# A change to a kernel

A Trainium2 kernel in raw Bass. Each change is traced through the code before it is run; then its result is given, and at the end why.

## The inputs

From the reference program:

~~~python
kernel_name = 'mk_gnn_resnorm_d4_gnn_r32_69cb88'
~~~

The reference program's inputs, by name, type and shape:

~~~text
x: float32 [3125, 128]
src: int32 [103125]
dst: int32 [103125]
edge_weight: float32 [103125]
L0_gnn_weight: float32 [128, 128]
L0_gnn_b: float32 [128]
L1_gnn_W: float32 [128, 128]
L1_gnn_att_src: float32 [4, 32]
L1_gnn_att_dst: float32 [4, 32]
L1_gnn_gat_bias: float32 [128]
L1_gnn_skip_W: float32 [128, 128]
L1_gnn_skip_b: float32 [128]
L1_gnn_ln_g: float32 [128]
L1_gnn_ln_b: float32 [128]
L2_gnn_Wq: float32 [128, 128]
L2_gnn_Wk: float32 [128, 128]
L2_gnn_Wv: float32 [128, 128]
L2_gnn_Wo: float32 [128, 128]
L3_gnn_w1_l: float32 [128, 256]
L3_gnn_w1_r: float32 [128, 256]
L3_gnn_b1: float32 [256]
L3_gnn_w2_l: float32 [256, 128]
L3_gnn_w2_r: float32 [256, 128]
L3_gnn_b2: float32 [128]
~~~

## The kernel

This version passes the check below. Parts that the changes do not touch are left out, as marked.

~~~python
from contextlib import ExitStack
import concourse.bass as bass
from concourse import mybir
F32 = mybir.dt.float32
BF16 = mybir.dt.bfloat16
I32 = mybir.dt.int32
I16 = mybir.dt.int16
ALU = mybir.AluOpType
ACT = mybir.ActivationFunctionType
AX_X = mybir.AxisListType.X
P = 128
N = 3125
D = 128
E = 103125
NT = -(-N // P)
NP = NT * P
REST = N - (NT - 1) * P
BANK = 512
CW = 400
NCW = NP // CW
HALF = NP // 2
HB = NCW // 2
UN = 5
HEADS = 4
PAIR = 64
C = D // HEADS
# ... lines 27 to 49 left out
EPS_LN = 1e-5
# ... lines 51 to 58 left out
        self.L0_gnn_weight = ins["L0_gnn_weight"]
        self.L0_gnn_b = ins["L0_gnn_b"]
        self.L1_gnn_W = ins["L1_gnn_W"]
        self.L1_gnn_att_src = ins["L1_gnn_att_src"]
        self.L1_gnn_att_dst = ins["L1_gnn_att_dst"]
# ... lines 64 to 78 left out
class NormBuffers:
    def __init__(self, sb, layer):
        self.s6 = sb(f"{layer}_ln_s6", [P, NT, 6])
        self.mean = sb(f"{layer}_ln_mean", [P, NT])
        self.dif = sb(f"{layer}_ln_dif", [P, NT])
        self.var = sb(f"{layer}_ln_var", [P, NT])
        self.root = sb(f"{layer}_ln_root", [P, NT])
def edge_tables(nc, k):
    with ExitStack() as ctx:
        def sb(name, shape, dt=F32):
            return ctx.enter_context(nc.sbuf_tensor(name, shape, dt))
        def sem(name):
            return ctx.enter_context(nc.semaphore(name))
# ... lines 92 to 95 left out
        pair = sb("pair", [P, ECT, P, 2])
# ... lines 97 to 104 left out
        ones = sb("ones", [P, P])
# ... lines 106 to 117 left out
        own = sb("own", [P, WT, 2 * P])
# ... lines 119 to 125 left out
        end = sb("end", [P, WT])
        crowd = sb("crowd", [P, WT])
        first = sb("first", [P, WT])
        more = sb("more", [P, WT])
        past = sb("past", [P, WT])
        before = sb("before", [P, WT])
        nought = sb("nought", [P, 2 * (NP - ROWS) * NP // P])
        ps = ctx.enter_context(nc.psum_tensor("ps_tab", [P, 8, BANK], F32))
# ... lines 134 to 141 left out
        block = ctx.enter_context(nc.Block())
# ... lines 143 to 147 left out
        BW = BT * P
# ... lines 149 to 219 left out
            def step(ins):
                count[0] += 1
                ins.then_inc(dve_done, 1)
                dve.wait_ge(dve_done, count[0])
# ... lines 224 to 365 left out
def build_matrices(nc, k):
    with ExitStack() as ctx:
        def sb(name, shape, dt=F32):
            return ctx.enter_context(nc.sbuf_tensor(name, shape, dt))
        def sem(name):
            return ctx.enter_context(nc.semaphore(name))
# ... lines 372 to 375 left out
        ps = ctx.enter_context(nc.psum_tensor("bm_ps", [P, 8, BANK], F32))
        used, lows, made, copied, redo_step, redo_made, redo_used, redo_copied, redo_stored = map(
            sem, ("bm_used", "bm_lows", "bm_made", "bm_copied", "bm_redo_step", "bm_redo_made", "bm_redo_used",
                  "bm_redo_copied", "bm_redo_stored"))
        stored = [[sem(f"bm_stored{s}{h}") for h in range(2)] for s in range(2)]
        block = ctx.enter_context(nc.Block())
        WHY = "the tables' ranges lie inside the columns"
        BANKS = 4
        PER_BANK = LW // BANKS
# ... lines 385 to 387 left out
        MOST = LAPS * LW * NCH
# ... lines 389 to 517 left out
def tile_columns(t, width=D, per_bank=4):
    return t // per_bank, (t % per_bank) * width
def flat(ps, columns=NP):
    return ps[:, :, :].rearrange("p b c -> p (b c)")[:, 0:columns]
def tiles_of(ps):
    return flat(ps).rearrange("p (t d) -> p t d", d=D)
def project(pe, ps, left, weights):
    for t in range(NT):
        b, c = tile_columns(t)
        for n, (lt, w) in enumerate(zip(left, weights)):
            last = pe.matmul(ps[:, b, c:c + D], lt[:, t * P:(t + 1) * P], w, start=n == 0, stop=True,
                             skip_group_check=n > 0)
    return last
def turn(pe, ps, nodes, ident):
    for t in range(NT):
        b, c = tile_columns(t)
        last = pe.transpose(ps[:, b, c:c + P], nodes[:, t, :], ident)
    return last
# ... lines 536 to 538 left out
        last = pe.transpose(ps[:, b, c:c + P], feats[:, t * P:(t + 1) * P], ident)
# ... lines 540 to 545 left out
        self.eng, self.sem, self.n = eng, sem, 0
    def step(self, ins):
        self.n += 1
        ins.then_inc(self.sem, 1)
        self.eng.wait_ge(self.sem, self.n)
def normalise(dve, ch, b, src, dst, var_ready, root_ready, n):
    for t in range(NT):
        last = dve.bn_stats(b.s6[:, t, :], src[:, t, :])
# ... lines 554 to 560 left out
    dve.tensor_scalar(b.var[:], b.var[:], 1.0 / D, EPS_LN, ALU.mult, ALU.add).then_inc(var_ready, 1)
    dve.wait_ge(root_ready, 2 * n - 1)
    ch.step(dve.reciprocal(b.root[:], b.root[:]))
    ch.step(dve.scalar_tensor_tensor(b.mean[:], b.mean[:], -1.0, b.root[:], ALU.mult, ALU.mult))
    dve.sem_inc(var_ready, 1)
    wide = [P, SPLIT, D]
    src, dst = src[:, 0:SPLIT], dst[:, 0:SPLIT]
    ch.step(dve.tensor_tensor(dst, src, b.root[:, 0:SPLIT].unsqueeze(2).to_broadcast(wide), ALU.mult))
    ch.step(dve.tensor_tensor(dst, dst, b.mean[:, 0:SPLIT].unsqueeze(2).to_broadcast(wide), ALU.add))
    dve.wait_ge(root_ready, 2 * n)
def normalise_rest(act, b, src, dst, var_ready, root_ready, n):
    act.wait_ge(var_ready, 2 * n - 1)
    act.activation(b.root[:], b.var[:], ACT.Sqrt).then_inc(root_ready, 1)
    act.wait_ge(var_ready, 2 * n)
# ... lines 575 to 619 stand in the diff
    rows = matrix.rearrange("(t p) c -> t p c", p=P)
    with sp.Fori(0, NT // UN) as lap:
        for u in range(UN):
            t = lap * UN + u
# ... lines 624 to 635 stand in the diff
def mean_over_edges(nc, k, name, nodes, out_t, inv_deg, load_inv):
    with ExitStack() as ctx:
        def sem(what):
            return ctx.enter_context(nc.semaphore(f"{name}_{what}"))
        ring = ctx.enter_context(nc.sbuf_tensor(f"{name}_ring", [P, UN, NP], F32))
        left = ctx.enter_context(nc.sbuf_tensor(f"{name}_left", [P, UN, D], F32))
        counts = ctx.enter_context(nc.sbuf_tensor(f"{name}_counts", [P, UN, NP], BF16))
        parts = ctx.enter_context(nc.sbuf_tensor(f"{name}_parts", [P, UN, PARTS, D], BF16))
        ps = ctx.enter_context(nc.psum_tensor(f"{name}_ps", [P, 8, BANK], F32))
        loaded = [sem(f"loaded{u}") for u in range(UN)]
        left_ready, used, inv_in = sem("left_ready"), sem("used"), sem("inv_in")
        opened = sem("opened")
        rounded = sem("rounded")
        split = sem("split")
        block = ctx.enter_context(nc.Block())
# ... lines 651 to 657 left out
        def _(sp):
            load_tiles(sp, k.count_sr, ring, used, loaded)
            if load_inv:
                sp.dma_start(inv_deg[:], k.inv_deg_d.partition_broadcast(P)).then_inc(inv_in, 16)
        @block.gpsimd
        def _(pool):
            with pool.Fori(0, NT // UN) as lap:
                for u in range(UN):
# ... lines 666 to 669 left out
                    own = ring[:, u, bass.ds(t * P, P)]
# ... lines 671 to 695 left out
        def _(dve):
            def few():
                with dve.Fori(0, NT // UN) as lap:
                    for u in range(UN):
                        t = lap * UN + u
                        dve.wait_ge(left_ready, t + 1)
                        for i in range(PARTS):
                            dve.tensor_copy(parts[:, u, i, :], left[:, u, :]).then_inc(split, 1)
# ... lines 704 to 709 left out
                        dve.tensor_copy(counts[:, u, :], ring[:, u, :]).then_inc(rounded, 1)
# ... lines 711 to 713 left out
            dve.wait_ge(used, UN + NT)
            if load_inv:
# ... lines 716 to 812 stand in the diff
        def sem(name):
            return ctx.enter_context(nc.semaphore(name))
        TWO = 2
        WIDE = TWO * P
        SUPERS = -(-NT // TWO)
        LAST = SUPERS - 1
        RINGS = 6
        BLOCKS = 2
        PIECES = -(-NT // BLOCKS)
# ... lines 822 to 827 stand in the diff
        src_rows = sb("gr_src_rows", [P, HEADS, NP])
# ... lines 829 to 835 stand in the diff
        floor_u = sb("gr_floor_u", [P, HEADS, TWO])
        lift_u = sb("gr_lift_u", [P, HEADS, TWO])
        out_t = sb("gr_out_t", [P, P])
# ... lines 839 to 844 stand in the diff
         held_sp) = map(
            sem, ("gr_set_up", "gr_looped", "gr_masked", "gr_bests", "gr_small", "gr_ranged", "gr_turned", "gr_raised",
                  "gr_weighed", "gr_summed", "gr_drained", "gr_joined", "gr_kept", "gr_turned_n", "gr_taken_n",
                  "gr_stored", "gr_held", "gr_opened", "gr_levelled", "gr_held_sp"))
        node_stored = [sem(f"gr_node_stored{i}") for i in range(TWO)]
        block = ctx.enter_context(nc.Block())
        counts_out = k.count_sr.rearrange("(b p) c -> p b c", p=P)
        both = k.ident[0:ROWS, :].rearrange("p (q c) -> p q c", c=PAIR)[:, :, 0:C + 1]
        def need(eng, what, value):
            if not isinstance(value, int) or value > 0:
                eng.wait_ge(what, value)
        def is_super(g, which):
            return isinstance(g, int) and g == which
# ... lines 858 to 861 left out
        def each_super(eng, work):
            work(0)
            with eng.Fori(1, LAST - 1) as g:
                work(g)
            work(LAST - 1)
            work(LAST)
# ... lines 868 to 874 left out
        def _(sp):
# ... lines 876 to 882 left out
            def super_tile(g):
# ... lines 884 to 887 left out
                if not is_super(g, LAST):
                    for j in range(width(g + 1)):
                        load(g + 1, j)
                hold(sp, taken_n, counts_done(g), held_sp)
                w = width(g) * P
# ... lines 893 to 898 stand in the diff
            store_node(LAST, HEADS - 1)
            sp.wait_ge(stored, SUPERS * 16)
            for i in range(TWO):
                sp.wait_ge(node_stored[i], SUPERS * TWO * 16)
# ... lines 903 to 917 stand in the diff
                    pe.wait_ge(ranged, u + 1)
                    need(pe, raised, u * PIECES)
# ... lines 920 to 930 left out
            def turn_counts(g, part):
                first, blocks = ((0, CUT), (CUT, CUT), (2 * CUT, 1))[part]
# ... lines 933 to 976 left out
            def super_tile(g):
                for h in range(HEADS):
# ... lines 979 to 986 left out
                    if h == HEADS - 1 and not is_super(g, LAST):
# ... lines 988 to 990 left out
                    if before:
                        join(g0, h0)
# ... lines 993 to 1012 stand in the diff
                gather_chunk(LAST, HEADS - 1, i)
            join(LAST, HEADS - 1)
        @block.scalar
        def _(act):
            def mask(g, j):
                act.wait_ge(looped, g * TWO + (j + 1))
                need(act, bests, g * (2 * HEADS) - (1 - j))
                act.activation(closed[:, j], count[:, j], ACT.Relu, scale=-BIG, bias=big[:]).then_inc(masked, 1)
# ... lines 1021 to 1050 left out
            def super_tile(g):
                for h in range(HEADS):
# ... lines 1053 to 1061 left out
                    if h == 1 and not is_super(g, LAST):
                        for j in range(width(g + 1)):
                            mask(g + 1, j)
                    if h == HEADS - 1 and not is_super(g, LAST):
# ... lines 1066 to 1092 stand in the diff
                hold(dve, masked, g * TWO + (j + 1), held)
                done = g * (2 * HEADS) + (width(g) * h + j)
                if not isinstance(done, int) or done:
                    hold(dve, bests, done, held)
                n = columns(g)
                dve.tensor_tensor_reduce(out=unread[:, 0:n], in0=src_rows[:, h, 0:n],
                                         in1=closed[:, j, 0:n], scale=1.0, scalar=FLOOR, op0=ALU.subtract, op1=ALU.max,
                                         accum_out=best_u[:, h % TWO, j:j + 1]).then_inc(bests, 1)
            def level(g, pair):
                w = width(g)
                hs = slice(TWO * pair, TWO * pair + TWO)
                at = bass.ds(g * TWO, w)
                a_d8 = cols[:, HEADS + TWO * pair:HEADS + TWO * pair + TWO, at]
# ... lines 1106 to 1111 stand in the diff
                dve.scalar_tensor_tensor(top, top, 0.2, top, ALU.mult, ALU.max).then_inc(small, 1)
                dve.wait_ge(small, done + 2)
                dve.scalar_tensor_tensor(floor_u[:, hs, 0:w], top, -1.25, a_d2, ALU.mult, ALU.add).then_inc(small, 1)
                dve.wait_ge(small, done + 3)
                dve.tensor_tensor(lift_u[:, hs, 0:w], floor_u[:, hs, 0:w], a_d8, ALU.add).then_inc(levelled, 1)
# ... lines 1117 to 1140 left out
            def super_tile(g):
                for h in range(HEADS):
# ... lines 1143 to 1148 left out
                    if g2 is not None:
                        best(g2, h2, 0)
                    weigh_first(g, h)
                    if g2 is not None:
                        if width(g2) > 1:
# ... lines 1154 to 1162 stand in the diff
def finish_gat(nc, k):
    with ExitStack() as ctx:
        def sb(name, shape, dt=F32):
            return ctx.enter_context(nc.sbuf_tensor(name, shape, dt))
        def sem(name):
            return ctx.enter_context(nc.semaphore(name))
        XT = sb("fg_xt", [P, NP])
        node = sb("fg_node", [P, HEADS, NT, C + 1])
        inv = sb("fg_inv", [P, HEADS * NT])
        T = sb("fg_t", [P, NT, D])
# ... lines 1173 to 1176 left out
        ps = ctx.enter_context(nc.psum_tensor("fg_ps", [P, 8, BANK], F32))
        loaded, turned, copied, projected, chain, var_ready, root_ready = map(
            sem, ("fg_loaded", "fg_turned", "fg_copied", "fg_projected", "fg_chain", "fg_var", "fg_root"))
        block = ctx.enter_context(nc.Block())
        @block.sync
        def _(sp):
            sp.dma_start(node[:].rearrange("p h t c -> p h (t c)"), k.node_d).then_inc(loaded, 16)
            sp.dma_start(w[:], k.L1_gnn_skip_W).then_inc(loaded, 16)
            for n, v in enumerate((k.L1_gnn_gat_bias, k.L1_gnn_skip_b, k.L1_gnn_ln_g, k.L1_gnn_ln_b)):
                sp.dma_start(vecs[:, n], v.partition_broadcast(P)).then_inc(loaded, 16)
        @block.tensor
        def _(pe):
            turn(pe, ps, k.X, k.ident[:]).then_inc(turned, 1)
            pe.wait_ge(copied, 1)
            pe.wait_ge(loaded, 96)
            project(pe, ps, [XT], [w[:]]).then_inc(projected, 1)
        @block.scalar
        def _(act):
            act.wait_ge(turned, 1)
            act.activation(XT[:], flat(ps), ACT.Copy).then_inc(copied, 1)
            normalise_rest(act, b, T, T, var_ready, root_ready, 1)
            normalise_rest(act, b, T, k.X, var_ready, root_ready, 2)
# ... lines 1199 to 1218 left out
def attention_project(nc, k, QN, KT):
    with ExitStack() as ctx:
        wq = ctx.enter_context(nc.sbuf_tensor("ap_wq", [D, D], F32))
        wk = ctx.enter_context(nc.sbuf_tensor("ap_wk", [D, D], F32))
        ps = ctx.enter_context(nc.psum_tensor("ap_ps", [P, 8, BANK], F32))
        loaded = ctx.enter_context(nc.semaphore("ap_loaded"))
        turned = ctx.enter_context(nc.semaphore("ap_turned"))
        flipped = ctx.enter_context(nc.semaphore("ap_flipped"))
        made = ctx.enter_context(nc.semaphore("ap_made"))
        copied = ctx.enter_context(nc.semaphore("ap_copied"))
        block = ctx.enter_context(nc.Block())
        @block.sync
        def _(sp):
            sp.dma_start(wq[:], k.L2_gnn_Wq).then_inc(loaded, 16)
            sp.dma_start(wk[:], k.L2_gnn_Wk).then_inc(loaded, 16)
# ... lines 1234 to 1253 left out
        def _(dve):
            dve.wait_ge(turned, 1)
            dve.tensor_copy(k.XT[:, 4 * BANK:NP], flat(ps)[:, 4 * BANK:NP]).then_inc(flipped, 1)
            for b in range(NCW):
                dve.wait_ge(made, NCW + b + 1)
                dve.tensor_copy(KT[:, b * CW:(b + 1) * CW], ps[:, b, 0:CW])
def attend_rows(nc, k, QN, KT, acc_t, z, deg):
    with ExitStack() as ctx:
        def sb(name, shape, dt=F32):
            return ctx.enter_context(nc.sbuf_tensor(name, shape, dt))
        def sem(name):
            return ctx.enter_context(nc.semaphore(name))
        RING = 4
        PIECES = ((4, 0, 4), (5, 4, 4), (6, 8, 4), (4, 12, 4), (5, 16, 4), (6, 20, 4), (4, 24, 1))
# ... lines 1268 to 1271 left out
        left = sb("ar_left", [P, RING, P])
# ... lines 1273 to 1279 left out
        ps = ctx.enter_context(nc.psum_tensor("ar_ps", [P, 8, BANK], F32))
        loaded = [sem(f"ar_loaded{u}") for u in range(RING)]
# ... lines 1282 to 1284 left out
        block = ctx.enter_context(nc.Block())
# ... lines 1286 to 1294 left out
        def _(sp):
            def load(t, u, lap):
                sp.wait_ge(weighed, t * 2 + 2)
                load_rows(sp, counts[:, u, :], k.count_rs, t).then_inc(loaded[u], 16)
            each_tile_of(sp, load)
        @block.gpsimd
        def _(pool):
            pool.memset(big[:], BIG).then_inc(big_set, 1)
            def copy(t, u, lap):
                pool.wait_ge(scored, t * 2 + 2)
                pool.tensor_copy(left[:, u, :], QN[:, bass.ds(t * P, P)]).then_inc(left_ready, 1)
            each_tile_of(pool, copy)
# ... lines 1307 to 1358 left out
            def mask(t, u, lap):
                act.wait_ge(loaded[u], lap * 16 + 16)
                act.wait_ge(bounds, t * 2 + 1)
                act.activation(closed[:, u % 2], counts[:, u, :], ACT.Relu, scale=-BIG, bias=big[:]).then_inc(masked, 1)
# ... lines 1363 to 1414 left out
            def measure(t, u):
                dve.tensor_reduce(deg[:, bass.ds(t, 1)], counts[:, u % RING, :], AX_X, ALU.add)
# ... lines 1417 to 1439 left out
        def sb(name, shape, dt=F32):
            return ctx.enter_context(nc.sbuf_tensor(name, shape, dt))
        def sem(name):
            return ctx.enter_context(nc.semaphore(name))
# ... lines 1444 to 1451 left out
        T = sb("fa_t", [P, NT, D])
        b = NormBuffers(sb, "att")
        ps = ctx.enter_context(nc.psum_tensor("fa_ps", [P, 8, BANK], F32))
        loaded, joined, copied, projected, chain, var_ready, root_ready, x_ready, x_turned = map(
            sem, ("fa_loaded", "fa_joined", "fa_copied", "fa_projected", "fa_chain", "fa_var", "fa_root", "fa_x",
                  "fa_turned"))
        deg_ready, deg_turned, deg_copied, stored = map(sem, ("fa_deg_ready", "fa_deg_turned", "fa_deg_copied",
                                                               "fa_stored"))
        block = ctx.enter_context(nc.Block())
        @block.sync
        def _(sp):
            sp.dma_start(wv[:], k.L2_gnn_Wv).then_inc(loaded, 16)
            sp.dma_start(wo[:], k.L2_gnn_Wo).then_inc(loaded, 16)
            sp.wait_ge(deg_copied, 1)
            sp.dma_start(k.inv_deg_d.rearrange("(t p) -> t p", p=P), inv_t[:]).then_inc(stored, 16)
            sp.wait_ge(stored, 16)
# ... lines 1468 to 1510 left out
        def sb(name, shape, dt=F32):
            return ctx.enter_context(nc.sbuf_tensor(name, shape, dt))
        def sem(name):
            return ctx.enter_context(nc.semaphore(name))
# ... lines 1515 to 1521 left out
        ps = ctx.enter_context(nc.psum_tensor("sh_ps", [P, 8, BANK], F32))
        loaded, made, hid, y_made, y_out, own_made = map(
            sem, ("sh_loaded", "sh_made", "sh_hid", "sh_y_made", "sh_y_out", "sh_own_made"))
        block = ctx.enter_context(nc.Block())
# ... lines 1526 to 1555 left out
        def _(dve):
            dve.wait_ge(y_made, 1)
            dve.tensor_copy(Y[:], tiles_of(ps)).then_inc(y_out, 1)
# ... lines 1559 to 1569 left out
        def sb(name, shape, dt=F32):
            return ctx.enter_context(nc.sbuf_tensor(name, shape, dt))
        def sem(name):
            return ctx.enter_context(nc.semaphore(name))
        T = sb("fs_t", [P, NT, D])
        b = NormBuffers(sb, "sage")
        ps = ctx.enter_context(nc.psum_tensor("fs_ps", [P, 8, BANK], F32))
        chain, z_ready, gated, turned, var_ready, root_ready, x_ready, stored = map(
            sem, ("fs_chain", "fs_z", "fs_gated", "fs_turned", "fs_var", "fs_root", "fs_x", "fs_stored"))
        block = ctx.enter_context(nc.Block())
# ... lines 1580 to 1588 left out
        def _(act):
            act.wait_ge(z_ready, 1)
            act.activation(agg[:], agg[:], ACT.Sigmoid).then_inc(gated, 1)
            normalise_rest(act, b, T, T, var_ready, root_ready, 1)
        @block.tensor
        def _(pe):
            pe.wait_ge(gated, 1)
            turn_back(pe, ps, agg, k.ident[:]).then_inc(turned, 1)
        @block.sync
        def _(sp):
            sp.wait_ge(x_ready, 1)
            sp.dma_start(k.out[0:(NT - 1) * P, :].rearrange("(t p) d -> p t d", p=P), T[:, 0:NT - 1, :]
                         ).then_inc(stored, 16)
            sp.dma_start(k.out[(NT - 1) * P:N, :], T[0:REST, NT - 1, :]).then_inc(stored, 16)
            sp.wait_ge(stored, 32)
# ... lines 1604 to 1608 left out
        def _(pool):
            pool.sem_clear(range(min(free), max(free) + 1))
def program(nc, ins, out):
    k = Kernel(ins, out)
    def dram(name, shape, dt=F32):
        return nc.dram_tensor(name, shape, dt, kind="Internal").ap()
# ... lines 1615 to 1620 left out
    k.weight_rs = by_part[1]
# ... lines 1622 to 1624 left out
    with ExitStack() as ctx:
        def sb(name, shape, dt=F32):
            return ctx.enter_context(nc.sbuf_tensor(name, shape, dt))
        k.X = sb("X", [P, NT, D])
        k.ident = sb("ident", [P, P])
        k.zeros = sb("zeros", [P, CW], BF16)
        with ExitStack() as edges:
            def esb(name, shape, dt=F32):
                return edges.enter_context(nc.sbuf_tensor(name, shape, dt))
            k.chunk_in = [ctx.enter_context(nc.semaphore(f"chunk_in{b}")) for b in range(BATCHES)]
            k.own_in = [ctx.enter_context(nc.semaphore(f"own_in{b}")) for b in range(BATCHES)]
# ... lines 1636 to 1644 left out
            edge_tables(nc, k)
            build_matrices(nc, k)
        deg = sb("deg", [P, NT])
# ... lines 1648 to 1661 stand in the diff
        with (nc.sbuf_tensor("QN", [P, NP], F32) as QN, nc.sbuf_tensor("KT", [P, NP], F32) as KT,
              nc.sbuf_tensor("acc_t", [P, NP], F32) as acc_t, nc.sbuf_tensor("att_z", [P, NT, 2], F32) as z):
# ... lines 1664 to 1667 left out
        with (nc.sbuf_tensor("inv_deg", [P, NP], F32) as inv_deg, nc.sbuf_tensor("Y", [P, NT, D], F32) as Y,
              nc.sbuf_tensor("own_t", [P, NP], F32) as own_t, nc.sbuf_tensor("agg3", [P, NP], F32) as agg):
# ... lines 1670 to 1692 left out
~~~

## The check

Each version is built for the chip and then run in the instruction-level simulator with its race detector on. The run must end, and the outputs must be finite and agree with the reference within bounds. A version can fail by a data race, a semaphore race, a deadlock, NaN or inf, wrong values, a read of memory that it has not written, or a refusal by the build. The simulator fills memory that was never written with NaN and refuses most reads of bytes that still belong to an earlier tile.

## Change 1, to the kernel above

~~~diff
--- before.py
+++ after.py
@@ -575,45 +575,6 @@
     for t in range(SPLIT, NT):
         last = act.activation(dst[:, t], src[:, t], ACT.Identity, scale=b.root[:, t:t + 1], bias=b.mean[:, t:t + 1])
     last.then_inc(root_ready, 1)
-def aggregate(nc, k, name, matrix, nodes, out_t):
-    with ExitStack() as ctx:
-        ring = ctx.enter_context(nc.sbuf_tensor(f"{name}_ring", [P, UN, NP], F32))
-        left = ctx.enter_context(nc.sbuf_tensor(f"{name}_left", [P, UN, D], F32))
-        ps = ctx.enter_context(nc.psum_tensor(f"{name}_ps", [P, 8, BANK], F32))
-        loaded = [ctx.enter_context(nc.semaphore(f"{name}_loaded{u}")) for u in range(UN)]
-        left_ready = ctx.enter_context(nc.semaphore(f"{name}_left_ready"))
-        used = ctx.enter_context(nc.semaphore(f"{name}_used"))
-        block = ctx.enter_context(nc.Block())
-        @block.sync
-        def _(sp):
-            with sp.Fori(0, NT // UN) as lap:
-                for u in range(UN):
-                    t = lap * UN + u
-                    sp.wait_ge(used, t + 1)
-                    load_rows(sp, ring[:, u, :], matrix, t).then_inc(loaded[u], 16)
-        @block.gpsimd
-        def _(pool):
-            copy_left(pool, nodes, left, used, left_ready)
-        @block.tensor
-        def _(pe):
-            open_sums(pe, k, ps)
-            pe.sem_inc(used, UN)
-            with pe.Fori(0, NT // UN) as lap:
-                for u in range(UN):
-                    pe.wait_ge(loaded[u], lap * 16 + 16)
-                    pe.wait_ge(left_ready, lap * UN + (u + 1))
-                    for b in range(NCW):
-                        last = pe.matmul(ps[:, b, 0:CW], left[:, u, :], ring[:, u, b * CW:(b + 1) * CW],
-                                         start=False, stop=True, skip_group_check=True)
-                    last.then_inc(used, 1)
-        @block.scalar
-        def _(act):
-            act.wait_ge(used, UN + NT)
-            act.activation(out_t[:, 0:HALF].rearrange("p (b c) -> p b c", c=CW), ps[:, 0:HB, 0:CW], ACT.Copy)
-        @block.vector
-        def _(dve):
-            dve.wait_ge(used, UN + NT)
-            dve.tensor_copy(out_t[:, HALF:NP].rearrange("p (b c) -> p b c", c=CW), ps[:, HB:NCW, 0:CW])
 def load_rows(sp, tile, matrix, t):
     return sp.dma_start(tile.rearrange("p (t h l) -> p t h l", t=1, l=SL), matrix[:, bass.ds(t, 1)])
 def load_tiles(sp, matrix, ring, used, loaded):
@@ -624,12 +585,6 @@
             sp.wait_ge(used, t + 1)
             sp.dma_start(ring[:, u, :].unsqueeze(1), rows[bass.ds(t, 1)].rearrange("t p c -> p t c")
                          ).then_inc(loaded[u], 16)
-def copy_left(pool, nodes, left, used, left_ready):
-    with pool.Fori(0, NT // UN) as lap:
-        for u in range(UN):
-            t = lap * UN + u
-            pool.wait_ge(used, t + 1)
-            pool.tensor_copy(left[:, u, :].unsqueeze(1), nodes[:, bass.ds(t, 1), :]).then_inc(left_ready, 1)
 def open_sums(pe, k, ps):
     for b in range(NCW):
         pe.matmul(ps[:, b, 0:CW], k.zeros[:, 0:P], k.zeros[:, 0:CW], start=True, stop=True)
@@ -716,97 +671,7 @@
                 dve.wait_ge(inv_in, 16)
             dve.tensor_tensor(out_t[:].rearrange("p (b c) -> p b c", c=CW), ps[:, :, 0:CW],
                               inv_deg[:].rearrange("p (b c) -> p b c", c=CW), ALU.mult)
-def finish_gcn(nc, k, agg):
-    with ExitStack() as ctx:
-        def sb(name, shape, dt=F32):
-            return ctx.enter_context(nc.sbuf_tensor(name, shape, dt))
-        def sem(name):
-            return ctx.enter_context(nc.semaphore(name))
-        w = sb("gcn_w", [D, D])
-        bias = sb("gcn_bias", [P, D])
-        T = sb("gcn_t", [P, NT, D])
-        b = NormBuffers(sb, "gcn")
-        ps = ctx.enter_context(nc.psum_tensor("gcn_ps", [P, 8, BANK], F32))
-        loaded, projected, chain, var_ready, root_ready, x_ready, x_turned = map(
-            sem, ("gcn_loaded", "gcn_projected", "gcn_chain", "gcn_var", "gcn_root", "gcn_x", "gcn_turned"))
-        block = ctx.enter_context(nc.Block())
-        @block.sync
-        def _(sp):
-            sp.dma_start(w[:], k.L0_gnn_weight).then_inc(loaded, 16)
-            sp.dma_start(bias[:], k.L0_gnn_b.partition_broadcast(P)).then_inc(loaded, 16)
-        @block.tensor
-        def _(pe):
-            pe.wait_ge(loaded, 32)
-            project(pe, ps, [agg], [w[:]]).then_inc(projected, 1)
-            pe.wait_ge(x_ready, 1)
-            turn(pe, ps, k.X, k.ident[:]).then_inc(x_turned, 1)
-        @block.vector
-        def _(dve):
-            ch = Chain(dve, chain)
-            dve.wait_ge(projected, 1)
-            ch.step(dve.tensor_tensor(T[:], tiles_of(ps), bias[:].unsqueeze(1).to_broadcast([P, NT, D]), ALU.add))
-            ch.step(dve.scalar_tensor_tensor(T[:], T[:], 0.0, k.X[:], ALU.max, ALU.add))
-            normalise(dve, ch, b, T[:], k.X[:], var_ready, root_ready, 1)
-            dve.sem_inc(x_ready, 1)
-        @block.scalar
-        def _(act):
-            normalise_rest(act, b, T, k.X, var_ready, root_ready, 1)
-            act.wait_ge(x_turned, 1)
-            act.activation(k.XT[:, 0:NP], flat(ps), ACT.Copy)
-def gat_project(nc, k, heads, cols, watt):
-    with ExitStack() as ctx:
-        def sb(name, shape, dt=F32):
-            return ctx.enter_context(nc.sbuf_tensor(name, shape, dt))
-        def sem(name):
-            return ctx.enter_context(nc.semaphore(name))
-        w = sb("gat_w", [D, D])
-        att = sb("gat_att", [P, 2, HEADS, C])
-        mixed = sb("gat_mixed", [P, 2, HEADS, C])
-        ps = ctx.enter_context(nc.psum_tensor("gatp_ps", [P, 8, BANK], F32))
-        loaded, ones, watt_ready, projected, copied = map(
-            sem, ("gp_loaded", "gp_ones", "gp_watt", "gp_projected", "gp_copied"))
-        chain = sem("gp_chain")
-        block = ctx.enter_context(nc.Block())
-        @block.sync
-        def _(sp):
-            sp.dma_start(w[:], k.L1_gnn_W).then_inc(loaded, 16)
-            for s, a in ((0, k.L1_gnn_att_src), (1, k.L1_gnn_att_dst)):
-                sp.dma_start(att[:, s].rearrange("p h c -> p (h c)"), a.rearrange("h c -> (h c)").partition_broadcast(P)
-                             ).then_inc(loaded, 16)
-        @block.gpsimd
-        def _(pool):
-            pool.memset(heads[:], 1.0).then_inc(ones, 1)
-        @block.tensor
-        def _(pe):
-            pe.wait_ge(loaded, 48)
-            project(pe, ps, [k.XT], [w[:]]).then_inc(projected, 1)
-            pe.wait_ge(watt_ready, 1)
-            for t in range(NT):
-                last = pe.matmul(ps[:, 7, t * 8:(t + 1) * 8], k.XT[:, t * P:(t + 1) * P], watt[:], start=True,
-                                 stop=True, skip_group_check=True)
-            last.then_inc(projected, 1)
-        @block.vector
-        def _(dve):
-            ch = Chain(dve, chain)
-            dve.wait_ge(loaded, 48)
-            for s in range(2):
-                ch.step(dve.tensor_tensor(mixed[:, s], w[:].rearrange("p (h c) -> p h c", c=C), att[:, s], ALU.mult))
-            dve.tensor_reduce(watt[:], mixed[:].rearrange("p s h c -> p (s h) c"), AX_X, ALU.add
-                              ).then_inc(watt_ready, 1)
-            dve.wait_ge(projected, 2)
-            parts = ps[:, 7, 0:8 * NT].rearrange("p (t k) -> p t k", k=2 * HEADS)
-            for n, (first, factor) in enumerate(((0, 0.2), (HEADS, 0.8), (HEADS, 0.2))):
-                last = dve.tensor_scalar(cols[:, n * HEADS:(n + 1) * HEADS].rearrange("p k t -> p t k"),
-                                         parts[:, :, first:first + HEADS], factor, None, ALU.mult)
-            last.then_inc(copied, 1)
-        @block.scalar
-        def _(act):
-            act.wait_ge(projected, 1)
-            act.wait_ge(ones, 1)
-            for h in range(HEADS):
-                last = act.activation(heads[:, h, :, 0:C], tiles_of(ps)[:, :, h * C:(h + 1) * C], ACT.Copy)
-            last.then_inc(copied, 1)
-def gat_rows(nc, k, heads, cols, watt, e):
+def gcn_gat_rows(nc, k, heads, cols, e):
     with ExitStack() as ctx:
         def sb(name, shape, dt=F32):
             return ctx.enter_context(nc.sbuf_tensor(name, shape, dt))
@@ -822,6 +687,12 @@
         CUT = RINGS * BLOCKS
         ROWS = PAIR + C + 1
         FLOOR = -1.0e29
+        WIDTH = D + 3 * HEADS
+        GROUPS = ((0, 12), (12, 20), (20, 25))
+        PLACES = (((0, 0, 3), (1, 3, 3), (2, 6, 3), (7, 9, 3)), ((0, 12, 3), (1, 15, 3), (2, 18, 2)),
+                  ((4, 20, 3), (5, 23, 2)))
+        PER_BANK = BANK // P
+        TURNS = NT // PER_BANK + 1
         count = sb("gr_count", [P, TWO, NP])
         closed = sb("gr_closed", [P, TWO, NP], BF16)
         big = sb("gr_big", [P, 1])
@@ -829,7 +700,22 @@
         count_t = sb("gr_count_t", [P, NT, WIDE])
         r = sb("gr_r", [P, TWO, NP])
         wide_watt = sb("gr_wide_watt", [P, HEADS, P])
-        XT = e[:].rearrange("p t c -> p (t c)")[:, 0:NP]
+        e_flat = e[:].rearrange("p t c -> p (t c)")
+        XT = e_flat[:, 0:NP]
+        HT = e_flat[:, NP:2 * NP]
+        agg = r[:, 0, :]
+        T = r[:, 1, :].rearrange("p (t d) -> p t d", d=D)
+        left = e_flat[:, 0:UN * D].rearrange("p (u d) -> p u d", d=D)
+        att = e_flat[:, UN * D:(UN + 2) * D].rearrange("p (s h c) -> p s h c", s=2, c=C)
+        mixed = e_flat[:, (UN + 2) * D:(UN + 4) * D].rearrange("p (s h c) -> p s h c", s=2, c=C)
+        ring = [src_rows[:, u, :] for u in range(HEADS)] + [
+            count_t[:].rearrange("p t c -> p (t c)")[:, 0:NP]]
+        gcn_w = sb("gr_gcn_w", [D, D])
+        gcn_bias = sb("gr_gcn_bias", [D, 1])
+        mixing = sb("gr_mixing", [D, WIDTH])
+        watt = sb("gr_watt", [P, 2 * HEADS])
+        eps = sb("gr_eps", [P, 1])
+        norm = NormBuffers(sb, "gcn")
         unread = sb("gr_unread", [P, NP], BF16)
         best_u = sb("gr_best_u", [P, TWO, TWO])
         peak = sb("gr_peak", [P, TWO, TWO])
@@ -839,6 +725,12 @@
         node = sb("gr_node", [P, TWO, TWO * (C + 1)])
         ps = ctx.enter_context(nc.psum_tensor("gr_ps", [P, 8, BANK], F32))
         spread, rows_made, rows_kept = map(sem, ("gr_spread", "gr_rows_made", "gr_rows_kept"))
+        gcn_in = [sem(f"gr_gcn_in{u}") for u in range(UN)]
+        (weights_in, gcn_left, gcn_used, sums_by_act, sums_by_dve, layered, rectified, turned_h, normed, var_ready,
+         root_ready, x_ready, x_turned, xt_out, headed, heads_out, cols_out, watt_step, padded) = map(
+            sem, ("gr_weights_in", "gr_gcn_left", "gr_gcn_used", "gr_sums_by_act", "gr_sums_by_dve", "gr_layered",
+                  "gr_rectified", "gr_turned_h", "gr_normed", "gr_var", "gr_root", "gr_x_ready", "gr_x_turned",
+                  "gr_xt_out", "gr_headed", "gr_heads_out", "gr_cols_out", "gr_watt_step", "gr_padded"))
         loaded = [sem(f"gr_loaded{j}") for j in range(TWO)]
         (set_up, looped, masked, bests, small, ranged, turned, raised, weighed, summed, drained, joined, kept, turned_n,
          taken_n, stored, held, opened, levelled,
@@ -893,6 +785,16 @@
                 sp.dma_start(counts_out[:, :, bass.ds(g * WIDE, w)], count_t[:, :, 0:w]).then_inc(stored, 16)
                 for h in range(HEADS - 1):
                     store_node(g, h)
+            sp.dma_start(gcn_w[:], k.L0_gnn_weight).then_inc(weights_in, 16)
+            sp.dma_start(gcn_bias[:], k.L0_gnn_b.rearrange("(p a) -> p a", a=1)).then_inc(weights_in, 16)
+            sp.dma_start(mixing[:, 0:D], k.L1_gnn_W).then_inc(weights_in, 16)
+            for s, a in ((0, k.L1_gnn_att_src), (1, k.L1_gnn_att_dst)):
+                sp.dma_start(att[:, s].rearrange("p h c -> p (h c)"), a.rearrange("h c -> (h c)").partition_broadcast(P)
+                             ).then_inc(weights_in, 16)
+            with sp.Fori(0, NT // UN) as lap:
+                for u in range(UN):
+                    sp.wait_ge(gcn_used, lap * UN + (u + 1))
+                    load_rows(sp, ring[u], k.weight_rs, lap * UN + u).then_inc(gcn_in[u], 16)
             load(0, 0)
             load(0, 1)
             each_super(sp, super_tile)
@@ -903,15 +805,62 @@
         @block.gpsimd
         def _(pool):
             pool.memset(big[:], BIG).then_inc(set_up, 1)
-            pool.memset(r[:, :, N:NP], 0.0).then_inc(set_up, 1)
+            pool.memset(eps[:], EPS_LN).then_inc(set_up, 1)
+            pool.memset(heads[:], 1.0).then_inc(set_up, 1)
+            with pool.Fori(0, NT // UN) as lap:
+                for u in range(UN):
+                    t = lap * UN + u
+                    pool.wait_ge(gcn_used, t + 1)
+                    pool.tensor_copy(left[:, u, :].unsqueeze(1), k.X[:, bass.ds(t, 1), :]).then_inc(gcn_left, 1)
             def super_tile(g):
                 for j in range(width(g)):
                     pool.wait_ge(loaded[j], g * 16 + 16)
                     own = count[:, j, bass.ds((g * TWO + j) * P, P)]
                     pool.tensor_tensor(own, own, k.ident[:], ALU.add).then_inc(looped, 1)
-            each_super(pool, super_tile)
+            super_tile(0)
+            pool.wait_ge(layered, NCW)
+            pool.wait_ge(x_ready, len(GROUPS))
+            pool.memset(r[:, :, N:NP], 0.0).then_inc(padded, 1)
+            with pool.Fori(1, LAST - 1) as g:
+                super_tile(g)
+            super_tile(LAST - 1)
+            super_tile(LAST)
         @block.tensor
         def _(pe):
+            def gcn_sums():
+                open_sums(pe, k, ps)
+                pe.sem_inc(gcn_used, UN)
+                with pe.Fori(0, NT // UN) as lap:
+                    for u in range(UN):
+                        pe.wait_ge(gcn_in[u], lap * 16 + 16)
+                        pe.wait_ge(gcn_left, lap * UN + (u + 1))
+                        for b in range(NCW):
+                            last = pe.matmul(ps[:, b, 0:CW], left[:, u, :], ring[u][:, b * CW:(b + 1) * CW],
+                                             start=False, stop=True, skip_group_check=True)
+                        last.then_inc(gcn_used, 1)
+            def gcn_layer(b):
+                pe.wait_ge(sums_by_dve if b // 2 % 2 else sums_by_act, b // 4 + 1)
+                pe.matmul(ps[:, b, 0:CW], gcn_w[:], agg[:, b * CW:(b + 1) * CW], start=True, stop=True
+                          ).then_inc(layered, 1)
+            def turn_h(j):
+                pe.wait_ge(rectified, min(NCW, -(-BANK * (j + 1) // CW)))
+                for t in range(PER_BANK * j, min(NT, PER_BANK * (j + 1))):
+                    last = pe.transpose(ps[:, j, t % PER_BANK * P:(t % PER_BANK + 1) * P], HT[:, t * P:(t + 1) * P],
+                                        k.ident[:])
+                last.then_inc(turned_h, 1)
+            def turn_x(n):
+                pe.wait_ge(x_ready, n + 1)
+                for t in range(*GROUPS[n]):
+                    b, c = tile_columns(t)
+                    last = pe.transpose(ps[:, b, c:c + P], k.X[:, t, :], k.ident[:])
+                last.then_inc(x_turned, 1)
+            def mix(n):
+                pe.wait_ge(xt_out, n + 1)
+                for b, first, tiles in PLACES[n]:
+                    for i in range(tiles):
+                        last = pe.matmul(ps[:, b, i * WIDTH:(i + 1) * WIDTH], XT[:, (first + i) * P:(first + i + 1) * P],
+                                         mixing[:], start=True, stop=True)
+                last.then_inc(headed, 1)
             def turn_piece(g, h, i):
                 u = g * HEADS + h
                 if i == 0:
@@ -993,20 +942,56 @@
                     if h == 0:
                         last_counts(g)
                     gather_first(g, h)
-            def source_rows(h):
+            def source_rows(h, half):
+                need(pe, rows_kept, 2 * h + half - 1)
+                for b in range(HB):
+                    c = half * HALF + b * CW
+                    last = pe.matmul(ps[:, half * HB + b, 0:CW], wide_watt[:, h, :], XT[:, c:c + CW], start=True,
+                                     stop=True)
+                last.then_inc(rows_made, 1)
+            gcn_sums()
+            pe.wait_ge(weights_in, 5 * 16)
+            for b in range(3):
+                gcn_layer(b)
+            turn_h(0)
+            gcn_layer(3)
+            turn_h(1)
+            gcn_layer(4)
+            turn_h(2)
+            gcn_layer(5)
+            gcn_layer(6)
+            turn_h(3)
+            gcn_layer(7)
+            for j in range(4, TURNS):
+                turn_h(j)
+            turn_x(0)
+            pe.wait_ge(spread, 1)
+            mix(0)
+            turn_x(1)
+            pe.wait_ge(xt_out, 2)
+            pe.wait_ge(heads_out, 1)
+            pe.wait_ge(cols_out, 1)
+            source_rows(0, 0)
+            turn_x(2)
+            pe.wait_ge(xt_out, 3)
+            source_rows(0, 1)
+            pe.wait_ge(rows_kept, 1)
+            mix(1)
+            pe.wait_ge(rows_kept, 2)
+            mix(2)
+            pe.wait_ge(heads_out, 2)
+            pe.wait_ge(cols_out, 2)
+            source_rows(1, 0)
+            pe.wait_ge(heads_out, 3)
+            pe.wait_ge(cols_out, 3)
+            source_rows(1, 1)
+            for h in range(2, HEADS):
                 for half in range(2):
-                    need(pe, rows_kept, 2 * h + half - 1)
-                    for b in range(HB):
-                        c = half * HALF + b * CW
-                        last = pe.matmul(ps[:, half * HB + b, 0:CW], wide_watt[:, h, :], XT[:, c:c + CW], start=True,
-                                         stop=True)
-                    last.then_inc(rows_made, 1)
-            pe.wait_ge(spread, 1)
-            for h in range(HEADS):
-                source_rows(h)
+                    source_rows(h, half)
             pe.wait_ge(rows_kept, 2 * HEADS)
             pe.matmul(ps[:, 7, 0:P], k.zeros[:, 0:P], k.zeros[:, 0:P], start=True, stop=True).then_inc(opened, 1)
-            pe.wait_ge(set_up, 2)
+            pe.wait_ge(set_up, 3)
+            pe.wait_ge(padded, 1)
             first_counts(0)
             each_super(pe, super_tile)
             for i in range(RINGS, PIECES):
@@ -1066,27 +1051,101 @@
                         take_counts(g + 1, 0)
                     if before:
                         keep(g0, h0)
-            act.wait_ge(set_up, 2)
+            def keep_rows(h, half):
+                act.wait_ge(rows_made, 2 * h + half + 1)
+                act.activation(src_rows[:, h, half * HALF:(half + 1) * HALF].rearrange("p (b c) -> p b c", c=CW),
+                               ps[:, half * HB:(half + 1) * HB, 0:CW], ACT.Copy).then_inc(rows_kept, 1)
+            def take_sums(piece):
+                cut = slice(2 * piece * CW, 2 * (piece + 1) * CW)
+                act.activation(agg[:, cut].rearrange("p (b c) -> p b c", c=CW), ps[:, 2 * piece:2 * piece + 2, 0:CW],
+                               ACT.Copy).then_inc(sums_by_act, 1)
+            def deviate(n):
+                tiles = slice(*GROUPS[n])
+                act.wait_ge(var_ready, n + 1)
+                act.activation(norm.root[:, tiles], norm.var[:, tiles], ACT.Sqrt, scale=1.0 / D, bias=eps[:]
+                               ).then_inc(root_ready, 1)
+            def take_x(n):
+                first, end = GROUPS[n]
+                act.wait_ge(x_turned, n + 1)
+                act.activation(XT[:, first * P:end * P], flat(ps)[:, first * P:end * P], ACT.Copy).then_inc(xt_out, 1)
+            def take_heads(n):
+                act.wait_ge(headed, n + 1)
+                for b, first, tiles in PLACES[n]:
+                    last = act.activation(heads[:, :, first:first + tiles, 0:C].rearrange("p h s c -> p s h c"),
+                                          ps[:, b, 0:tiles * WIDTH].rearrange("p (s w) -> p s w", w=WIDTH)[:, :, 0:D]
+                                          .rearrange("p s (h c) -> p s h c", c=C), ACT.Copy)
+                last.then_inc(heads_out, 1)
+            act.wait_ge(set_up, 3)
+            act.wait_ge(watt_step, 3)
             act.activation(wide_watt[:], watt[:, 0:HEADS].unsqueeze(2).to_broadcast([P, HEADS, P]), ACT.Copy, scale=0.8
                            ).then_inc(spread, 1)
-            def keep_rows(h):
+            act.wait_ge(gcn_used, UN + NT)
+            take_sums(0)
+            take_sums(2)
+            for b in range(NCW):
+                act.wait_ge(layered, b + 1)
+                act.activation(HT[:, b * CW:(b + 1) * CW], ps[:, b, 0:CW], ACT.Relu, bias=gcn_bias[:]).then_inc(rectified, 1)
+            deviate(0)
+            mask(0, 0)
+            take_x(0)
+            deviate(1)
+            take_heads(0)
+            mask(0, 1)
+            take_x(1)
+            deviate(2)
+            keep_rows(0, 0)
+            take_x(2)
+            keep_rows(0, 1)
+            take_heads(1)
+            take_heads(2)
+            for h in range(1, HEADS):
                 for half in range(2):
-                    act.wait_ge(rows_made, 2 * h + half + 1)
-                    act.activation(src_rows[:, h, half * HALF:(half + 1) * HALF].rearrange("p (b c) -> p b c", c=CW),
-                                   ps[:, half * HB:(half + 1) * HB, 0:CW], ACT.Copy).then_inc(rows_kept, 1)
-            keep_rows(0)
-            mask(0, 0)
-            mask(0, 1)
-            for h in range(1, HEADS):
-                keep_rows(h)
+                    keep_rows(h, half)
             act.wait_ge(opened, 1)
+            act.wait_ge(cols_out, len(GROUPS))
             take_counts(0, 0)
             each_super(act, super_tile)
             drain(LAST, HEADS - 1)
             keep(LAST, HEADS - 1)
         @block.vector
         def _(dve):
-            dve.wait_ge(set_up, 2)
+            def take_sums(piece):
+                cut = slice(2 * piece * CW, 2 * (piece + 1) * CW)
+                dve.tensor_copy(agg[:, cut].rearrange("p (b c) -> p b c", c=CW), ps[:, 2 * piece:2 * piece + 2, 0:CW]
+                                ).then_inc(sums_by_dve, 1)
+            def add_x(n):
+                first, end = GROUPS[n]
+                dve.wait_ge(turned_h, -(-end // PER_BANK))
+                steps.step(dve.tensor_tensor(T[:, first:end], tiles_of(ps)[:, first:end], k.X[:, first:end], ALU.add))
+            def measure(n):
+                first, end = GROUPS[n]
+                own = slice(first, end)
+                for t in range(first, end):
+                    last = dve.bn_stats(norm.s6[:, t, :], T[:, t, :])
+                steps.step(last)
+                dve.tensor_tensor(norm.mean[:, own], norm.s6[:, own, 1], norm.s6[:, own, 4], ALU.add)
+                dve.tensor_tensor(norm.dif[:, own], norm.s6[:, own, 1], norm.s6[:, own, 4], ALU.subtract)
+                steps.step(dve.tensor_tensor(norm.var[:, own], norm.s6[:, own, 2], norm.s6[:, own, 5], ALU.add))
+                steps.step(dve.scalar_tensor_tensor(norm.dif[:, own], norm.dif[:, own], D / 4.0, norm.dif[:, own], ALU.mult,
+                                                    ALU.mult))
+                dve.tensor_tensor(norm.var[:, own], norm.var[:, own], norm.dif[:, own], ALU.add).then_inc(var_ready, 1)
+            def scale(n):
+                first, end = GROUPS[n]
+                own = slice(first, end)
+                dve.wait_ge(root_ready, n + 1)
+                steps.step(dve.reciprocal(norm.root[:, own], norm.root[:, own]))
+                steps.step(dve.scalar_tensor_tensor(norm.mean[:, own], norm.mean[:, own], -0.5, norm.root[:, own], ALU.mult,
+                                                    ALU.mult))
+                for t in range(first, end):
+                    last = dve.tensor_scalar(k.X[:, t, :], T[:, t, :], norm.root[:, t:t + 1], norm.mean[:, t:t + 1],
+                                             ALU.mult, ALU.add)
+                last.then_inc(x_ready, 1)
+            def take_cols(n):
+                dve.wait_ge(headed, n + 1)
+                for b, first, tiles in PLACES[n]:
+                    last = dve.tensor_copy(cols[:, :, first:first + tiles].rearrange("p k t -> p t k"),
+                                           ps[:, b, 0:tiles * WIDTH].rearrange("p (t w) -> p t w", w=WIDTH)[:, :, D:WIDTH])
+                last.then_inc(cols_out, 1)
             def best(g, h, j):
                 if is_super(g, 0):
                     hold(dve, rows_kept, 2 * h + 2, held)
@@ -1106,6 +1165,8 @@
                 a_d2 = cols[:, 2 * HEADS + TWO * pair:2 * HEADS + TWO * pair + TWO, at]
                 top = peak[:, :, 0:w]
                 done = (g * TWO + pair) * 3
+                if is_super(g, 0) and pair == 0:
+                    dve.wait_ge(cols_out, len(GROUPS))
                 dve.wait_ge(bests, g * (2 * HEADS) + (TWO * w * pair + TWO * w))
                 dve.tensor_tensor(top, best_u[:, :, 0:w], a_d8, ALU.add).then_inc(small, 1)
                 dve.wait_ge(small, done + 1)
@@ -1154,9 +1215,38 @@
                             best(g2, h2, 1)
                         if h2 % TWO:
                             level(g2, h2 // TWO)
-            for h in range(TWO):
-                for j in range(TWO):
-                    best(0, h, j)
+            steps = Chain(dve, normed)
+            dve.wait_ge(weights_in, 5 * 16)
+            for s in range(2):
+                last = dve.tensor_tensor(mixed[:, s], mixing[:, 0:D].rearrange("p (h c) -> p h c", c=C), att[:, s], ALU.mult
+                                         ).then_inc(watt_step, 1)
+            dve.wait_ge(watt_step, 2)
+            dve.tensor_reduce(watt[:], mixed.rearrange("p s h c -> p (s h) c"), AX_X, ALU.add).then_inc(watt_step, 1)
+            dve.wait_ge(watt_step, 3)
+            for n, (first, factor) in enumerate(((0, 0.2), (HEADS, 0.8), (HEADS, 0.2))):
+                at = D + n * HEADS
+                last = dve.tensor_scalar(mixing[:, at:at + HEADS], watt[:, first:first + HEADS], factor, None, ALU.mult)
+            steps.step(last)
+            dve.wait_ge(gcn_used, UN + NT)
+            take_sums(1)
+            take_sums(3)
+            add_x(0)
+            measure(0)
+            add_x(1)
+            scale(0)
+            measure(1)
+            add_x(2)
+            scale(1)
+            measure(2)
+            take_cols(0)
+            scale(2)
+            dve.wait_ge(padded, 1)
+            best(0, 0, 0)
+            best(0, 0, 1)
+            take_cols(1)
+            take_cols(2)
+            best(0, 1, 0)
+            best(0, 1, 1)
             level(0, 0)
             each_super(dve, super_tile)
             weigh_rest(LAST, HEADS - 1)
@@ -1648,14 +1738,8 @@
         k.many = sb("many", [1, 1], I32)
         with (nc.sbuf_tensor("heads", [P, HEADS, NT, C + 1], F32) as heads,
               nc.sbuf_tensor("att_cols", [P, 3 * HEADS, NT], F32) as cols,
-              nc.sbuf_tensor("att_watt", [P, 2 * HEADS], F32) as watt,
               nc.sbuf_tensor("exponentials", [P, NT, 2 * P], F32) as e):
-            k.XT = e[:].rearrange("p t c -> p (t c)")[:, 0:NP]
-            with nc.sbuf_tensor("agg0", [P, NP], F32) as agg:
-                aggregate(nc, k, "agg_gcn", k.weight_rs, k.X, agg)
-                finish_gcn(nc, k, agg)
-            gat_project(nc, k, heads, cols, watt)
-            gat_rows(nc, k, heads, cols, watt, e)
+            gcn_gat_rows(nc, k, heads, cols, e)
         finish_gat(nc, k)
         k.XT = sb("XT", [P, NP])
         clear_semaphores(nc)
~~~

### Trace

1. Hunks in order.
- `aggregate`, `copy_left`, `finish_gcn` and `gat_project` are removed with their blocks, PSUM tensors and semaphores; `gat_rows` becomes `gcn_gat_rows`.
- Constants: `WIDTH` = 140, `GROUPS`, `PLACES`, `PER_BANK` = 4, `TURNS` = 7.
- Views: `XT`, `HT`, `left`, `att`, `mixed` in `e`; `agg`, `T` in `r`; `ring` in `src_rows` and `count_t`. New tensors `gcn_w`, `gcn_bias`, `mixing`, `watt`, `eps`, `norm`.
- Semaphores: 5 `gcn_in` and 19 more.
- SP: five weight DMAs on `weights_in`, then the ring loop.
- Pool: three memsets on `set_up`, the `left` copies, a delayed padding memset.
- PE: sums, layer, transposes, `mix` and `source_rows` over banks 0-7.
- ACT and DVE: evacuations, normalisation, `take_heads`, `take_cols`; a `cols_out` wait in `level`.
- `program` makes one call.

2. Ring protocol. `pe.sem_inc(gcn_used, UN)` gives 5. Trip t of SP and Pool waits for t+1: trips 0-4 pass at once, trip 5 needs 6 (tile 0's last matmul), trip 24 needs 25 (tile 19, same slot 4). The end value 30 equals `UN + NT`. Each slot has its own `gcn_in[u]`, waited at `lap * 16 + 16`. `weights_in` is waited only at 80, the full count of five DMAs. This protocol holds.

3. Aliases in `e_flat` (6400 columns): `left` 0:640, `att` 640:896, `mixed` 896:1152, `HT` 3200:6400. `take_x(0)` writes 0:1536 over the first three. ACT has by then passed `watt_step` 3 (reads of `att` and `mixed` complete) and `gcn_used` 30 (reads of `left` complete). `keep_rows` overwrites `ring[0..3]` on ACT after that same wait.

4. Are the twelve new columns of `mixing` ready for `mix(0)`? DVE closes them with `steps.step(last)` before `take_sums(1)`; PE waits on `sums_by_dve` in `gcn_layer(2)`. Ordered through that chain. `wide_watt` is covered by `spread`.

5. First evacuation. ACT reads banks 0-1 and 4-5, DVE banks 2-3 and 6-7, so no bank is shared. `gcn_layer(b)` waits: b=0,1 ACT 1; b=2,3 DVE 1; b=4,5 ACT 2; b=6,7 DVE 2. Each is the copy that empties bank b and writes its `agg` columns.

6. `turn_h(j)` waits for `rectified` ≥ ceil(512(j+1)/400): 2, 3, 4, 6, 7, 8, 8. Bank j's Relu is number j+1, always within that count. PE issues layer 2 before needing 3, layer 3 before 4, layer 5 before 6, layer 7 before 7 and 8, so no cycle forms. `add_x` waits for 3, 5, 7 and reads banks 0-2, 3-4, 5-6, while later transposes write higher banks only.

7. `turn_x(n)` overwrites banks that `add_x` read. `turn_x(0)`: banks 0-2, after `x_ready` 1, after `add_x(0)`. `turn_x(1)`: banks 3-4; `turn_x(2)`: banks 5-6; each follows its stepped `add_x` on DVE. `mix(0)` writes banks 0, 1, 2 after `xt_out` 1, and bank 7, last read by the eighth Relu, which `turn_h(5)` waited for. 420 columns fit one bank.

8. Normalisation values. With half-means m1, m2: mean = (m1+m2)/2, hence the factor -0.5; the variance sum gains D/4·(m1−m2)², then `scale=1.0 / D`, `bias=eps[:]`. The field order of `s6` comes from lines 554-560, which are left out. `eps` is written before `act.wait_ge(set_up, 3)`; all three waits on `set_up` use the full 3. `gcn_bias` as [D,1] suits the feature-major layer output, and ACT reaches it through `layered` after PE's wait for 80. Scaling the columns of `watt` before the matmul equals scaling afterwards, up to rounding.

9. Who reads the banks `mix(n)` fills? Two engines, on one signal. ACT: `act.wait_ge(headed, n + 1)` then `act.activation(heads[...], ps[:, b, 0:tiles * WIDTH]...[:, :, 0:D])`. DVE: `dve.wait_ge(headed, n + 1)` then `dve.tensor_copy(cols[...], ps[:, b, 0:tiles * WIDTH]...[:, :, D:WIDTH])`. Both loop over the same `PLACES[n]`, all 128 partitions. The columns are disjoint, the banks and quadrants identical. The removed `gat_project` had ACT on banks 0-6 and DVE on bank 7.

10. Does anything order `take_heads(0)` and `take_cols(0)` (banks 0, 1, 2, 7)? DVE's waits before `take_cols(0)` on ACT: `sums` none, `root_ready` 2 in `scale(1)`. That comes from `deviate(1)`, which precedes `take_heads(0)`. ACT's latest waits before `take_heads(0)` on DVE: `var_ready` 2, and `x_turned` 1 through `x_ready` 1, all earlier than `take_cols(0)`. `headed` 1 carries nothing of DVE later than `x_ready` 1 and nothing of ACT later than `xt_out` 1. DVE never waits on `heads_out`; ACT waits on `cols_out` only after all `keep_rows`. The pair is unordered.

11. Groups 1 and 2. `best(0, 0, ·)` holds DVE until `rows_kept` 2, after which ACT's next work is `take_heads(1)` while DVE reaches `take_cols(1)`. Both wait for `headed` 2 and read banks 0-2, then `headed` 3 and banks 4-5. No wait links them. The Trainium skill's page "PSUM — Partial Sum Buffer" states that a ScalarE read with a VectorE read of one bank and quadrant collides even on disjoint columns, raising an error and returning wrong data. That is a bank conflict in all three groups.

12. Later PSUM reuse. `source_rows(0, 0)` writes banks 0-3 after `xt_out` 2, `heads_out` 1, `cols_out` 1. `source_rows(0, 1)` writes 4-7 after `xt_out` 3. `mix(1)` waits `rows_kept` 1, `mix(2)` waits 2. `source_rows(1, 0)` and `(1, 1)` wait for counts 2 and 3 of both readers; later heads use `need(pe, rows_kept, 2 * h + half - 1)`. These writers are all guarded.

13. Cycle check. `take_cols(0)` needs `headed` 1, which needs only `x_ready` 1. `scale(2)` needs `deviate(2)`, behind `take_x(1)`, which needs `x_ready` 2, given earlier. `padded` needs `layered` 8 and `x_ready` 3, both before `dve.wait_ge(padded, 1)`; those waits also cover the last reads of `agg` and `T` in columns 3125:3200. `best(0, 0, 0)` needs `rows_kept` 2, which depends on `cols_out` 1 and `xt_out` 3 only. No wait is left unmet.

14. Space. The new tensors add 512 + 4 + 560 + 4 + 1000 bytes per partition (`watt` only moves), against a total that the omitted lines prevent forming. The block gains 24 semaphores; the number free is not printed. How `count_t` is first rewritten by `take_counts` lies in omitted lines, though ACT is past `gcn_used` 30 there.

15. Weighing. Semaphore counts, aliases and PSUM writers close. The fault shown by printed lines is the unordered ACT and DVE reading of the same banks after `headed`, first for banks 0, 1, 2, 7 in group 0, and also in groups 1 and 2. The missing order holds on every schedule. If the detector let read against read on a bank pass, the version would probably pass; a refusal for space or semaphores is possible but unshown. The forecast is a PSUM bank conflict between `take_heads` and `take_cols`.

Verdict before the run: it fails with a data race (chance of passing: 27 in 100).

### Result

The version failed with a data race.

~~~text
PsumBankConflict: PSUM bank conflict (core 0): Activation READ(gr_ps) and the earlier DVE READ(gr_ps) both use PSUM bank 0, partitions 0-31, and nothing orders them: the earlier instruction is DVE instruction #436 and engine Activation is only synchronized with DVE instructions through #414.
Prior Instruction I-5270 : DVE TensorCopy wait:S[gr_headed]>=1 out=[dt.float32@att_cols_set:[[300, 128], [1, 3], [25, 12]]] in=[dt.float32@gr_ps_set+128:[[4096, 128], [140, 3], [1, 12]]] 
Current Instruction I-4203 : ACT Activation wait:S[gr_headed]>=1 out=[dt.float32@heads_set:[[3300, 128], [33, 3], [825, 4], [1, 32]]] in=[dt.float32@gr_ps_set:[[4096, 128], [140, 3], [1, 128]], 0, 1, 0] func=ActivationFunctionType.Copy 
~~~

## Trying a fix

Steps 9 to 11 found this fault. The message's ACT read of 128 columns in bank 0 is `take_heads(0)`; DVE #436, reading 12 columns from column 128, is `take_cols(0)`. ACT's knowledge stops at DVE #414. Each `take_cols(n)` must wait for `take_heads(n)`, in all three groups.

~~~diff
--- before.py
+++ after.py
@@ -1143,4 +1143,5 @@
             def take_cols(n):
                 dve.wait_ge(headed, n + 1)
+                dve.wait_ge(heads_out, n + 1)
                 for b, first, tiles in PLACES[n]:
                     last = dve.tensor_copy(cols[:, :, first:first + tiles].rearrange("p k t -> p t k"),
~~~

`heads_out` is raised by the last copy of each group, so every DVE read follows ACT's reads. No cycle appears: `take_heads(0)` needs `var_ready` 2 and `x_ready` 1, both earlier on DVE; `take_heads(1)` and `take_heads(2)` need `x_ready` 3 and `cols_out` 1, also earlier. Their PE work waits for no later `cols_out`. No memory or semaphore is added. The remaining risk is a second fault in the later GAT supertiles, whose lines are partly left out. Chance of passing: 84 in 100.

The patched version passed the check.

The run confirms that the three ordered pairs pass the check; it was not run on a chip. The patch cures the fault, giving up the overlap of each group's two copies. "must wait for `take_heads(n)`" is too strong: an order the other way would also separate the reads. The older wait on `headed` is now redundant, since `take_heads(n)` makes it first. No run tested groups 1 and 2 alone.

## Why change 1 failed

The deciding rule comes from the Trainium skill's page "PSUM — Partial Sum Buffer": two engines may not use one bank and quadrant at once, even as two readers on disjoint columns. A chip is harmed when the reads overlap, with a collision error and wrong data read. Before the change no wait between the readers was needed, because `gat_project` gave each of the two its own banks.

The trace in hindsight. The forecast was right. Steps 9 and 10 decided it: same banks, same signal, no linking wait; step 11 supplied the rule.

Step 8 is false in "all three waits on `set_up` use the full 3": the changed code prints two, PE's and ACT's, and the diff deletes `dve.wait_ge(set_up, 2)`; both use 3, so the forecast is untouched. Step 13 is false in saying that `rows_kept` 2 depends on `cols_out` 1 and `xt_out` 3 "only": `source_rows(0, 0)` also waits for `heads_out` 1, as step 12 says, and no cycle follows from it. The same step's "needs only `x_ready` 1" of `headed` 1 is false in the same way: before `mix(0)` PE also waits for `xt_out` 1 and `spread` 1, and neither needs anything that DVE does after `take_cols(0)`.

Steps 8 and 14 rested on left-out lines. The results settle that the detector reports read against read, and that the build had space and semaphores. The conflicts in groups 1 and 2 were not reported; the patched version orders those pairs too.

To carry over. When a change packs two results into one PSUM bank and lets ScalarE and VectorE each copy out a part, check for a wait between the two readers per bank and quadrant; a shared wait on the producer and disjoint columns do not separate them.
